# A change to a kernel

A Trainium2 kernel in raw Bass. Each change is traced through the code before it is run; then its result is given, and at the end why.

## The inputs

From the reference program:

~~~python
kernel_name = 'mk_seq_postln_d1_jaxref_r8_4daf74'
~~~

The reference program's inputs, by name, type and shape:

~~~text
L0_attn_x: float32 [16, 256, 128]
L0_attn_w_norm_in: float32 [128]
L0_attn_conv_w: float32 [128, 4]
L0_attn_conv_b: float32 [128]
L0_attn_wq: float32 [128, 512]
L0_attn_wk: float32 [128, 512]
L0_attn_wv: float32 [128, 1024]
L0_attn_w_out: float32 [1024, 128]
L0_attn_w_spike: float32 [128, 512]
L0_attn_w_au: float32 [128, 64]
L0_attn_b_au: float32 [64]
L0_attn_w_ad: float32 [64, 512]
L0_attn_b_ad: float32 [512]
L0_attn_alpha_spike: float32 [1, 8, 64]
L0_attn_w_beta: float32 [128, 8]
L0_attn_b_beta: float32 [8]
L0_attn_beta_spike: float32 [1, 8, 64]
L0_attn_w_hn: float32 [8, 128]
L0_attn_w_u1: float32 [128, 64]
L0_attn_b_u1: float32 [64]
L0_attn_w_u2: float32 [64, 128]
L0_attn_b_u2: float32 [128]
L0_attn_w_ffn: float32 [128]
L0_attn_w_ff1: float32 [128, 512]
L0_attn_w_ff3: float32 [128, 512]
L0_attn_w_ff2: float32 [512, 128]
L0_ffn_centroids: float32 [8, 128]
L0_ffn_ln_g: float32 [8, 128]
L0_ffn_ln_b: float32 [8, 128]
L0_ffn_w1: float32 [8, 512, 128]
L0_ffn_b1: float32 [8, 512]
L0_ffn_w2: float32 [8, 128, 512]
L0_ffn_b2: float32 [8, 128]
~~~

## The kernel

This version passes the check below. Parts that the changes do not touch are left out, as marked.

~~~python
from contextlib import ExitStack
import concourse.bass as bass
from concourse import mybir
F32 = mybir.dt.float32
BF16 = mybir.dt.bfloat16
I32 = mybir.dt.int32
ALU = mybir.AluOpType
ACT = mybir.ActivationFunctionType
AX = mybir.AxisListType
P = 128
NB, NT, D = 16, 256, 128
H, DK, DV = 8, 64, 128
HP = H // 2
CH = 32
# ... lines 15 to 17 left out
GB = P // CH
UN = HP * NG * 2
R = 64
FF = 512
FT = FF // P
E = 8
# ... lines 24 to 30 left out
TILES = 2 * NG
EXP_LOG_SET = 6
STEPS = HP + 3
PACES = 2 + CH // 4
KEEP_WARM = 2
# ... lines 36 to 44 stand in the diff
RW = 2 * D + 2
ZFILL = 16
class Signal:
    def __init__(self, sem, per, start=0):
        self.sem, self.per, self.start = sem, per, start
    def at(self, c, n, back=0):
        return c.loop * self.per + (n + self.start + (c.plus - back) * self.per)
class Bank:
    def __init__(self, tensor, full, drained, fills):
        self.t, self.fills = tensor, list(fills)
        self.full = Signal(full, len(self.fills))
        self.drained = Signal(drained, len(self.fills), 1)
    def filled(self, c, fill, back=0):
        return self.full.at(c, self.fills.index(fill) + 1, back)
    def emptied(self, c, fill, back=0):
        return self.drained.at(c, self.fills.index(fill) + 1, back)
# ... lines 61 to 64 left out
        other.t, other.fills, other.full, other.drained = tensor, self.fills, self.full, self.drained
# ... lines 66 to 81 left out
def later(c):
    return looped(c) or c.plus > 0
# ... lines 84 to 86 left out
def build(nc, a, out):
    top = ExitStack()
    with top:
        sem = lambda name: top.enter_context(nc.semaphore(name))
        kept = lambda name, shape, dt=F32: top.enter_context(nc.sbuf_tensor(name, shape, dt))
        ctx = ExitStack()
        sb = lambda name, shape, dt=F32: ctx.enter_context(nc.sbuf_tensor(name, shape, dt))
        slot_d = nc.dram_tensor("slot_d", (E * SLOTS, RW), F32, kind="Internal").ap()
# ... lines 95 to 99 left out
        sb = lambda name, shape, dt=F32: ctx.enter_context(nc.sbuf_tensor(name, shape, dt))
# ... lines 101 to 112 left out
        self.ones, self.before = sb("ones", [P, P], BF16), sb("before", [P, P], BF16)
# ... lines 114 to 140 left out
        self.rows, self.ranks = bank("head_rows", ["ff"]), bank("head_ranks", ["rank"])
# ... lines 142 to 144 left out
        other.rows, other.ranks = self.rows.on(rows), self.ranks.on(ranks)
# ... lines 146 to 158 left out
def fill(pe, c, b, name, lhs, rhs, settle, rows=P):
    pe.wait_ge(b.drained.sem, b.freed(c, name))
    settle()
    pe.matmul(b.t[0:rows, :], lhs, rhs, start=True, stop=True).then_inc(b.full.sem, 1)
def head_on_tensor(pe, c, w, stage, settle=lambda: None):
# ... lines 164 to 177 left out
    if stage == "ff":
        pe.wait_ge(w.rows.drained.sem, w.rows.freed(c, "ff"))
        pe.wait_ge(hd.hid_ready.sem, hd.hid_ready.at(c, 2 * FT))
        pe.wait_ge(hd.xsum_ready.sem, hd.xsum_ready.at(c, 1))
        settle()
        for g in range(NG):
            rows = slice(P * g, P * g + P)
# ... lines 185 to 187 left out
        m.then_inc(w.rows.full.sem, 1)
# ... lines 189 to 195 left out
    if stage == "aff":
        pe.wait_ge(w.a.drained.sem, w.a.emptied(c, "xt"))
# ... lines 198 to 211 left out
def head_on_scalar(act, c, w, stage):
    hd = w.hd
    if stage == "tu":
        act.wait_ge(w.a.drained.sem, w.a.emptied(c, "u1"))
# ... lines 216 to 219 left out
    if stage == "rs":
# ... lines 221 to 224 left out
        act.wait_ge(w.a.drained.sem, w.a.emptied(c, "ms"))
# ... lines 226 to 243 left out
def head_on_vector(dve, c, w, stage, settle=lambda: None):
    hd = w.hd
    wide = lambda t: t.unsqueeze(2).broadcast_to([P, NG, E])
    if stage == "zu":
        dve.wait_ge(w.a.full.sem, w.a.filled(c, "u1"))
        dve.tensor_scalar(w.zu, w.a.t[0:R, :], 0.5, hd.bu1[:, 0:1], ALU.mult, ALU.add).then_inc(w.a.drained.sem, 1)
# ... lines 250 to 365 left out
def attention(nc, a, hd, slot_d, zeroed, ctx, sb, sem):
    a_d = nc.dram_tensor("a_d", (GB, CH, UN, CH), F32, kind="Internal").ap()
    u_d = nc.dram_tensor("u_d", (GB, NG, H, CH, CH), F32, kind="Internal").ap()
# ... lines 369 to 419 left out
    ub = sb("ub", [P, 2, 8, P])
    nv, r, w = sb("nv", [P, 4, DV]), sb("r", [P, 4, DV]), sb("w", [P, 4, DV])
# ... lines 422 to 427 left out
    psum = [ctx.enter_context(nc.psum_tensor(f"ps{i}", [P, 512], F32)) for i in range(8)]
# ... lines 429 to 443 left out
    bp = bank(2, "pred", of_pairs("kend") + predictions)
    bw = bank(3, "write", of_pairs("q") + of_tiles("w"))
    by = bank(4, "read", of_pairs("k") + reads)
    bv = bank(5, "value", values_turned)
# ... lines 448 to 459 left out
    s_conv, s_basic, s_cleared = sem("conv_const_loaded"), sem("first_constants_made"), sem("big_buffers_cleared")
# ... lines 461 to 482 left out
    u_stored = sig("u_stored", 16)
    ub_loaded = [sig(f"ub_loaded{j}", 128) for j in range(2)]
# ... lines 485 to 518 left out
    def _(sp_e):
# ... lines 520 to 527 left out
        for n, part in enumerate(slot_d.rearrange("(n r p) d -> n p r d", n=ZFILL, p=P)):
            first_row = empty[:, tiles * n:tiles * n + RW]
            rows = bass.AP(first_row.tensor, first_row.offset, [first_row.ap[0], [1, tiles], [1, RW]])
            sp_e.dma_start(part, rows).then_inc(zeroed, 16)
# ... lines 532 to 534 left out
        def body(c, nxt, last):
# ... lines 536 to 546 left out
            if later(c):
                sp_e.wait_ge(tri_done.sem, tri_done.at(c, 1, 1))
            for b4 in range(GB):
                sp_e.dma_start(na[CH * b4:CH * b4 + CH, :, :],
                               a_d[b4].rearrange("i u j -> u i j")).then_inc(na_loaded.sem, 16)
            sp_e.wait_ge(tri_done.sem, tri_done.at(c, 1))
            settle(c)
            if later(c):
                for j in range(2):
                    sp_e.wait_ge(ub_loaded[j].sem, ub_loaded[j].at(c, 128, 1))
            sp_e.dma_start(u_d.rearrange("b g h c i -> (b g h) (c i)"),
                           tu.rearrange("p c i -> p (c i)")).then_inc(u_stored.sem, 16)
            sp_e.wait_ge(u_stored.sem, u_stored.at(c, 16))
            settle(c)
            for g in range(NG):
                if g >= 2:
# ... lines 563 to 569 stand in the diff
        iterations(sp_e, lambda c: None, body)
    @block.gpsimd
    def _(pool):
        pool.dma_start(xt[:, :], a["xT"][0]).then_inc(x_loaded.sem, 16)
        for b in front_banks + main_banks + [bn, hd.a, hd.b, hd.rows, hd.ranks]:
# ... lines 575 to 577 left out
        pool.memset(meanw[:, :], 1.0 / D).then_inc(s_basic, 1)
        pool.memset(eps_t[:, :], EPS).then_inc(s_basic, 1)
        pool.memset(empty[:, 0:ROW_ID], 0.0).then_inc(empty_made, 1)
        pool.iota(empty[:, ROW_ID:].bitcast(I32), [[P, E * NT32]], base=NTOK, channel_multiplier=1).then_inc(empty_made, 1)
# ... lines 582 to 585 left out
        pool.iota(hd.region[:, :], [[SLOTS, E]], base=0, channel_multiplier=0,
# ... lines 587 to 617 left out
        def keep_h(c, now):
            if later(c):
                pool.wait_ge(bv.full.sem, bv.filled(c, f"v{TILES - 1}", 1))
# ... lines 621 to 623 left out
        def body(c, nxt, last):
# ... lines 625 to 637 left out
            for j in range(2):
                pool.wait_ge(bd[j].full.sem, bd[j].filled(c, f"d{TILES - 3}"))
# ... lines 640 to 661 left out
    def _(act):
        load_exp_log_table(nc, act)
        def square_x(f):
            if later(f):
# ... lines 666 to 668 left out
        def rsqrt_x(f):
# ... lines 670 to 672 left out
            act.wait_ge(b.drained.sem, b.emptied(f, "ms"))
            act.activation(rstd[:, :], rstd[:, :], ACT.Exp, scale=-0.5).then_inc(rstd_ready.sem, 1)
        def tokens(f):
            act.wait_ge(conv_step.sem, conv_step.at(f, 4))
            if later(f):
                act.wait_ge(au_ready.sem, au_ready.at(f, 1, 1))
            act.activation(tz[:, :], cacc.rearrange("p b t -> p (b t)"), ACT.Tanh).then_inc(tz_ready.sem, 1)
        def low_rank(f):
# ... lines 681 to 690 stand in the diff
                               scale=2.0).then_inc(b.drained.sem, 1)
        def decays(f, step):
            if step < 3:
                for p in ((0,), (1, 2), (3,))[step]:
                    x = mem[:, p, :, :].rearrange("p b t -> p (b t)")
                    act.wait_ge(xa_ready.sem, xa_ready.at(f, p + 1))
                    act.activation(x, x, ACT.Exp, scale=-1.0).then_inc(e1_ready.sem, 1)
            if step == 5:
                b = bank_of[f"cnt{HP - 1}"]
                act.wait_ge(b.drained.sem, b.emptied(f, f"cnt{HP - 1}"))
                x = mem[:, :, :, :].rearrange("p a b t -> p (a b t)")
                act.activation(x, x, ACT.Ln, bias=1.0).then_inc(l_ready.sem, 1)
                act.wait_ge(beta_step.sem, beta_step.at(f, 3))
                act.activation(beta[:, :], logit[:, :], ACT.Exp, scale=-1.0).then_inc(beta_step.sem, 1)
        def keys(c, p):
            s = p % 2
            if p >= 2 or later(c):
                act.wait_ge(kend_ready.sem, kend_ready.at(c, p - 1))
            if p == 0 and later(c):
                act.wait_ge(u_stored.sem, u_stored.at(c, 16, 1))
# ... lines 711 to 714 left out
        def squares(c, p):
            for j, name in ((0, "k"), (1, "q")):
# ... lines 717 to 719 left out
                elif later(c):
                    act.wait_ge(bd[j].full.sem, bd[j].filled(c, f"d{TILES - 1}", 1))
# ... lines 722 to 755 left out
        def ends_turned(c, p):
            b = bank_of[f"kend{p}"]
            act.wait_ge(b.full.sem, b.filled(c, f"kend{p}"))
            if p == 0 and later(c):
                for j in range(2):
                    act.wait_ge(bd[j].full.sem, bd[j].filled(c, f"d{TILES - 1}", 1))
            act.activation(kend_t[:, :, p, :], b.t[:, :].rearrange("p (g k) -> p g k", g=NG),
                           ACT.Copy).then_inc(b.drained.sem, 1)
        def body(c, nxt, last):
# ... lines 765 to 785 left out
            act.wait_ge(bn.drained.sem, bn.emptied(c, "ss"))
            act.sem_inc(norm_step.sem, 1)
            act.activation(sqn[:, :, :], sqn[:, :, :], ACT.Exp, scale=0.5).then_inc(norm_step.sem, 1)
            if nxt:
# ... lines 790 to 801 stand in the diff
                head_on_scalar(act, last, room, "rs")
                for t in range(FT):
                    head_on_scalar(act, last, room, t)
                load_exp_log_table(nc, act)
                for stage in ("rstd0", "xt", "rstd1"):
# ... lines 807 to 812 stand in the diff
                if last and i == 1:
                    head_on_scalar(act, last, room, "ea")
                if i < TILES:
                    act.wait_ge(bw.full.sem, bw.filled(c, f"w{i}"))
# ... lines 817 to 819 left out
                    act.activation(w[:, :, :].rearrange("p h v -> p (h v)"), bw.t[:, :],
                                   ACT.Copy).then_inc(bw.drained.sem, 1)
                if i % 2 and 2 < i < TILES:
                    projected(c, i // 2 - 1, last)
                if nxt and i == TILES - 1:
                    factors(nxt, 0, (0,))
                if i % 2 == 0 and 0 < i < TILES:
                    read_rstd(c, i // 2 - 1)
                if i < TILES:
# ... lines 829 to 835 left out
                if nxt and i + 1 < STEPS:
                    decays(nxt, i + 1)
                if i % 2 == 0 and 0 < i < TILES:
# ... lines 839 to 845 left out
        def first(c):
            square_x(c)
            act.wait_ge(s_basic, 4)
            rsqrt_x(c)
            act.wait_ge(s_const, n_const)
            act.activation(sumblk[:, :], sumblk_f, ACT.Copy).then_inc(s_zero, 1)
# ... lines 852 to 858 stand in the diff
                           ACT.Copy).then_inc(s_cleared, 1)
            act.activation(ub[:, :, :, :].rearrange("p a h v -> p (a h v)"), zero(2 * 8 * P),
                           ACT.Copy).then_inc(s_cleared, 1)
            for step in range(STEPS):
                decays(c, step)
# ... lines 864 to 866 left out
    def _(pe):
# ... lines 868 to 888 left out
        def decays(f, step):
            for p in ((0, 1), (2,), (3,), (), (), ())[step] if step < HP + 2 else ():
                b = bank_of[f"ab{p}"]
                if p == 0:
                    pe.wait_ge(au_ready.sem, au_ready.at(f, 1))
                pe.wait_ge(b.drained.sem, b.freed(f, f"ab{p}"))
                settle(f)
                pe.matmul(b.t[:, :], wad[:, P * p:P * p + P], au[:, :], start=True, stop=True).then_inc(b.full.sem, 1)
            for p in ((0,), (), (1,), (2,), (3,), ())[step] if step < HP + 2 else ():
                b = bank_of[f"cnt{p}"]
                if p == 0:
                    pe.wait_ge(sp_ready.sem, sp_ready.at(f, 1))
                pe.wait_ge(b.drained.sem, b.freed(f, f"cnt{p}"))
                settle(f)
                pe.matmul(b.t[:, :], sumblk[:, :], sp[:, p, :], start=True, stop=True).then_inc(b.full.sem, 1)
            if step == HP + 1:
                b = bank_of["beta"]
                pe.wait_ge(b.drained.sem, b.freed(f, "beta"))
                settle(f)
                units = b.t[:, 0:4 * UN].rearrange("p (a g n) -> p a g n", a=HP, g=NG)
                lin = b.t[:, 4 * UN:5 * UN].rearrange("p (a g h) -> p a g h", a=HP, g=NG)
                for g in range(NG):
                    for p in range(HP):
                        pe.matmul(units[:, p, g, :], sp[:, p, P * g:P * g + P], bsel[:, p, :], start=True, stop=True)
                for g in range(NG):
                    m = pe.matmul(lin[:, :, g, :], h[:, P * g:P * g + P],
                                  wbeta[:, :].rearrange("p (a h) -> p a h", h=2), start=True, stop=True)
                m.then_inc(b.full.sem, 1)
# ... lines 917 to 922 left out
        def squares(c, p):
            for j, name in enumerate("kq"):
                first, last = p == 0 and j == 0, p == HP - 1 and j == 1
                b = bank_of[f"{name}{p}"]
                pe.wait_ge(b.drained.sem, b.emptied(c, f"{name}{p}"))
                if first:
                    pe.wait_ge(bn.drained.sem, bn.freed(c, "ss"))
                    pe.wait_ge(front_banks[1].drained.sem, front_banks[1].emptied(c, f"cnt{HP - 1}"))
# ... lines 931 to 936 left out
        def leaves(c, p, runs):
# ... lines 938 to 942 left out
            for h2 in range(2):
                rows = slice(DK * h2, DK * h2 + DK)
# ... lines 945 to 955 left out
        def crosses(c, p, runs):
# ... lines 957 to 962 left out
            for h2 in range(2):
                rows = slice(DK * h2, DK * h2 + DK)
# ... lines 965 to 978 left out
        def predict(c, i, runs):
            g, q = i // 2, i % 2
            pe.wait_ge(bp.drained.sem, bp.freed(c, f"p{i}"))
            if i == 0:
                pe.wait_ge(kend_ready.sem, kend_ready.at(c, HP))
            if later(c):
                for j in range(2):
                    pe.wait_ge(bd[j].drained.sem, bd[j].emptied(c, f"d{i}", 1))
            settle(c)
            for hq in (0, 2, 1, 3):
                hp, h2 = 2 * q + hq // 2, hq % 2
                rows = slice(DK * h2, DK * h2 + DK)
# ... lines 991 to 998 left out
            m.then_inc(bp.full.sem, 1)
        def values(c, i):
# ... lines 1001 to 1003 left out
            pe.wait_ge(bv.drained.sem, bv.freed(c, f"v{i}"))
            settle(c)
            pe.matmul(bv.t[:, :], hv[:, P * g:P * g + P], wv[:, 512 * q:512 * q + 512],
                      start=True, stop=True).then_inc(bv.full.sem, 1)
# ... lines 1008 to 1016 left out
        def project(c, g):
            for q in range(2):
                b = bank_of[f"t{2 * g + q}"]
                pe.wait_ge(b.drained.sem, b.emptied(c, f"t{2 * g + q}"))
# ... lines 1021 to 1034 left out
        def body(c, nxt, last):
            runs = Count()
            if before(last):
                pe.wait_ge(hd.ranks.drained.sem, hd.ranks.emptied(before(last), "rank"))
# ... lines 1039 to 1057 left out
            if nxt:
                pe.wait_ge(bn.drained.sem, bn.emptied(c, "ss"))
# ... lines 1060 to 1068 left out
            pe.wait_ge(bw.drained.sem, bw.freed(c, "w0"))
# ... lines 1070 to 1079 left out
            for i in range(TILES + 1):
                g, q = i // 2, i % 2
                if i < TILES:
# ... lines 1083 to 1086 left out
                    if last and i == 5:
                        f = nxt if nxt else c
                        pe.wait_ge(front_banks[1].drained.sem, front_banks[1].emptied(f, f"cnt{HP - 1}"))
                        head_on_tensor(pe, last, room, "rank", lambda: settle(c))
                    pe.wait_ge(bp.drained.sem, bp.emptied(c, f"p{i}"))
                    if q == 0:
                        pe.wait_ge(ub_loaded[g % 2].sem, ub_loaded[g % 2].at(c, 64 * (g // 2) + 64))
                    pe.wait_ge(bw.drained.sem, bw.freed(c, f"w{i}"))
# ... lines 1095 to 1098 left out
                    m.then_inc(bw.full.sem, 1)
# ... lines 1100 to 1103 left out
                    pe.wait_ge(bw.drained.sem, bw.emptied(c, f"w{i}"))
                    pe.wait_ge(by.drained.sem, by.freed(c, f"y{i}"))
                    if last and i == 0:
                        pe.wait_ge(hd.rows.drained.sem, hd.rows.emptied(last, "ff"))
                    settle(c)
                    for hq in range(4):
                        hp, h2, cols = 2 * q + hq // 2, hq % 2, slice(DV * hq, DV * hq + DV)
# ... lines 1111 to 1116 left out
                    for hq in (0, 2, 1, 3):
                        hp, rows = 2 * q + hq // 2, slice(DK * (hq % 2), DK * (hq % 2) + DK)
                        cols = slice(DV * hq, DV * hq + DV)
# ... lines 1120 to 1129 left out
                    if last and i == 0:
                        pe.wait_ge(hd.a.drained.sem, hd.a.emptied(last, "xt"))
                        pe.wait_ge(hd.b.drained.sem, hd.b.emptied(last, "aff"))
                    settle(c)
                    for half in range(2):
# ... lines 1135 to 1137 left out
                        for j in range(2):
                            for h2 in range(2):
                                for x in range(2):
                                    b4, o = 2 * half + x, DV * (2 * half + j)
# ... lines 1142 to 1159 left out
        def late():
            pe.wait_ge(s_cleared, 2)
# ... lines 1162 to 1168 left out
    def _(dve):
# ... lines 1170 to 1172 left out
        def convolve(f):
# ... lines 1174 to 1183 left out
            dve.tensor_scalar(cacc, hn[:, :, 0:CH], convw[:, 0:1], convb[:, 0:1], ALU.mult,
                              ALU.add).then_inc(conv_step.sem, 1)
            for k in range(1, 4):
                dve.wait_ge(conv_step.sem, conv_step.at(f, k))
                dve.scalar_tensor_tensor(out=cacc, in0=hn[:, :, k:k + CH], scalar=convw[:, k:k + 1],
                                         in1=cacc, op0=ALU.mult, op1=ALU.add).then_inc(conv_step.sem, 1)
        def silu_tokens(f):
# ... lines 1191 to 1195 left out
            dve.scalar_tensor_tensor(out=h[:, :], in0=tz[:, :], scalar=1.0,
                                     in1=cacc.rearrange("p b t -> p (b t)"),
                                     op0=ALU.add, op1=ALU.mult).then_inc(h_ready.sem, 1)
        def low_rank(f):
            b = bank_of["au"]
            dve.wait_ge(b.full.sem, b.filled(f, "au"))
            dve.tensor_scalar(zau[:, :], b.t[0:R, :], 0.5, bau[:, 0:1], ALU.mult, ALU.add).then_inc(b.drained.sem, 1)
        def silu_low_rank(f):
            dve.wait_ge(tau_ready.sem, tau_ready.at(f, 1))
            dve.scalar_tensor_tensor(out=au[0:R, :], in0=tau, scalar=1.0, in1=zau[:, :],
                                     op0=ALU.add, op1=ALU.mult).then_inc(au_ready.sem, 1)
        def driven(f):
            for p in range(HP):
                b = bank_of[f"sd{p}"]
                dve.wait_ge(b.drained.sem, b.emptied(f, f"sd{p}"))
        def membrane(n):
            t = n // 2
            now = mem[:, :, :, t].rearrange("p a b -> p (a b)")
            last = carry[:, :] if t == 0 else mem[:, :, :, t - 1].rearrange("p a b -> p (a b)")
            if n:
                dve.wait_ge(rec_step, n)
            if n % 2 == 0:
                dve.scalar_tensor_tensor(out=residue[:, :], in0=last, scalar=THR2, in1=last,
                                         op0=ALU.is_gt, op1=ALU.subtract).then_inc(rec_step, 1)
            else:
                dve.scalar_tensor_tensor(out=now, in0=residue[:, :], scalar=-DECAY, in1=now,
                                         op0=ALU.mult, op1=ALU.add).then_inc(rec_step, 1)
        def alpha_input(f, p):
            x = mem[:, p, :, :].rearrange("p b t -> p (b t)")
            b = bank_of[f"ab{p}"]
            dve.wait_ge(b.full.sem, b.filled(f, f"ab{p}"))
            dve.scalar_tensor_tensor(out=x, in0=sp[:, p, :], scalar=aspike[:, p:p + 1], in1=b.t[:, :],
# ... lines 1228 to 1234 stand in the diff
                dve.tensor_copy(carry[:, :], mem[:, :, :, CH - 1].rearrange("p a b -> p (a b)"))
                dve.tensor_scalar(sp[:, :, :].rearrange("p a n -> p (a n)"),
                                  mem[:, :, :, :].rearrange("p a b t -> p (a b t)"), THR2, None,
# ... lines 1238 to 1243 stand in the diff
                if p + 2 < HP:
                    alpha_input(f, p + 2)
                x = mem[:, p, :, :].rearrange("p b t -> p (b t)")
# ... lines 1247 to 1252 left out
            if step == HP + 1:
# ... lines 1254 to 1256 left out
                dve.wait_ge(b.drained.sem, b.emptied(f, "beta"))
                dve.tensor_reduce(logit[:, :], s4[:, :, 0:3], AX.X, ALU.add).then_inc(beta_step.sem, 1)
                dve.wait_ge(beta_step.sem, beta_step.at(f, 1))
                dve.tensor_tensor(logit[:, :], logit[:, :], stat[:, 4 * UN:5 * UN], ALU.add).then_inc(beta_step.sem, 1)
                dve.wait_ge(beta_step.sem, beta_step.at(f, 2))
                logit4 = logit[:, :].rearrange("p (a g h) -> p a g h", a=HP, g=NG)
                dve.tensor_tensor(logit4, logit4, bbeta[:, :, :].unsqueeze(2).broadcast_to([P, HP, NG, 2]),
                                  ALU.add).then_inc(beta_step.sem, 1)
            if step == HP + 2:
                dve.wait_ge(beta_step.sem, beta_step.at(f, 4))
                dve.tensor_scalar(beta[:, :], beta[:, :], 1.0, None, ALU.add).then_inc(beta_step.sem, 1)
# ... lines 1268 to 1290 left out
        def cross_products(c, p):
# ... lines 1292 to 1301 left out
            if p == 0 and later(c):
                dve.wait_ge(by.full.sem, by.filled(c, f"y{TILES - 1}", 1))
            g3 = mem[:, p, :, :].rearrange("p b t -> p (b t)")
            dve.tensor_tensor(kq_start[:, p, :, :], kq[:, s, :, :], both(g3), ALU.mult)
            if p == 0 and later(c):
                for j in range(2):
                    dve.wait_ge(bd[j].drained.sem, bd[j].emptied(c, f"d{TILES - 1}", 1))
# ... lines 1309 to 1319 left out
        def mask_cross(c, p):
            b = bank_of[f"leaf{p}"]
            dve.wait_ge(b.drained.sem, b.emptied(c, f"leaf{p}"))
# ... lines 1323 to 1325 left out
            for n in range(2):
                o = abp[:, :, BLK * n + LEAF:BLK * n + BLK]
                dve.scalar_tensor_tensor(
                    out=o, in0=b.t[:, 0:256].rearrange("p (x n i) -> p x n i", n=2, i=LEAF)[:, :, n, :],
                    scalar=rowmask[:, n:n + 1], in1=o, op0=ALU.mult, op1=ALU.add).then_inc(cross_step.sem, 1)
            dve.wait_ge(cross_step.sem, cross_step.at(c, 2 * p + 2))
            dve.scalar_tensor_tensor(
                out=abp[:, :, BLK:CH], in0=b.t[:, 256:512].rearrange("p (x i) -> p x i", i=BLK),
                scalar=rowmask[:, 2:3], in1=abp[:, :, BLK:CH], op0=ALU.mult, op1=ALU.add).then_inc(b.drained.sem, 1)
# ... lines 1335 to 1339 left out
        def scale_read(c, g):
# ... lines 1341 to 1343 left out
            dve.tensor_tensor(ysb[:, g % 2, :, :], ysb[:, g % 2, :, :],
                              yr[:, :].unsqueeze(2).broadcast_to([P, H, DV]), ALU.mult).then_inc(yn_ready.sem, 1)
        def unit_rows_of(c, p):
            b = bank_of[f"cross{p}"]
            dve.wait_ge(b.drained.sem, b.emptied(c, f"cross{p}"))
            a3 = ab[:, p, 0, :, :]
            dve.tensor_tensor(a3, a3, eye[:, :].unsqueeze(1).broadcast_to([P, 8, CH]), ALU.add).then_inc(ab_ready.sem, 1)
            dve.wait_ge(ab_ready.sem, ab_ready.at(c, p + 1))
            if p == 2 and later(c):
                dve.wait_ge(ysum_step.sem, ysum_step.at(c, TILES, 1))
            dve.transpose(unit_rows[p], a3.rearrange("p u i -> p (u i)")).then_inc(turn_ready.sem, 1)
        def norms(c):
            dve.wait_ge(norm_step.sem, norm_step.at(c, 2))
            dve.tensor_scalar(nrm[:, :, :], sqn[:, :, :], EPS, None, ALU.add).then_inc(norm_step.sem, 1)
# ... lines 1358 to 1363 left out
            dve.tensor_scalar(q2[:, :], sqn[:, 1, :], 1.0 / DV, None, ALU.mult).then_inc(norm_step.sem, 1)
            dve.wait_ge(norm_step.sem, norm_step.at(c, 7))
        def scaled_rows(c, p):
            dve.wait_ge(turn_ready.sem, turn_ready.at(c, p + 1))
            ca4 = ca.rearrange("p (g u j) -> p g u j", g=NG, u=H)
            dve.tensor_tensor(ca4[:, :, 2 * p:2 * p + 2, :],
                              unit_rows[p].rearrange("p (g h j) -> p g h j", g=NG, h=2),
                              cvec[:, 8 * p:8 * p + 8].rearrange("p (g h) -> p g h", h=2).unsqueeze(3)
                              .broadcast_to([P, NG, 2, CH]), ALU.mult).then_inc(ca_ready.sem, 1)
        def solve(c, nxt, last):
            stages = {0: "y1", 5: "h2", 8: 0, 11: 1, 15: 2, 19: 3, 25: "stat0", 27: "xl", 28: "stat1", 30: "xh"}
            rest = [n for n in range(2 * CH)] if nxt else []
# ... lines 1376 to 1379 left out
                dve.wait_ge(b.full.sem, b.filled(c, f"kend{HP - 1}"))
                head_on_vector(dve, last, room, "zu")
            if nxt:
# ... lines 1383 to 1394 stand in the diff
                dve.wait_ge(tri_step, 2 * j + 1)
                dve.tensor_tensor(prod, tu[:, 0:n, j:j + 1].broadcast_to([P, n, m]),
                                  na[:, j + 1:CH, j].unsqueeze(1).broadcast_to([P, n, m]),
                                  ALU.mult).then_inc(tri_step, 1)
                if rest:
                    membrane(rest.pop(0))
                dve.wait_ge(tri_step, 2 * j + 2)
                i = dve.tensor_tensor(tu[:, 0:n, j + 1:CH], tu[:, 0:n, j + 1:CH], prod, ALU.subtract)
                i.then_inc(tri_step if j < CH - 2 else tri_done.sem, 1)
                if rest:
                    membrane(rest.pop(0))
# ... lines 1406 to 1409 left out
            for n in rest:
                membrane(n)
            dve.wait_ge(tri_step, 2 * CH - 2)
            dve.sem_clear(tri_step)
        def values(c, i):
            g, q = i // 2, i % 2
            dve.wait_ge(bv.full.sem, bv.filled(c, f"v{i}"))
            if i == 0:
                dve.wait_ge(tri_done.sem, tri_done.at(c, 1))
            if i:
                dve.wait_ge(bp.drained.sem, bp.emptied(c, f"p{i - 1}"))
            elif later(c):
                dve.wait_ge(bp.drained.sem, bp.emptied(c, f"p{TILES - 1}", 1))
            dve.tensor_tensor(nv[:, :, :].rearrange("p (a h) v -> p a h v", h=2),
# ... lines 1424 to 1429 stand in the diff
            if last:
                scale_read(last, NG - 1)
            cross_products(c, 0)
# ... lines 1433 to 1451 left out
                low_rank(nxt)
            solve(c, nxt, last)
            values(c, 0)
# ... lines 1455 to 1472 stand in the diff
                    n = i - 1
                    for j in range(2):
                        dve.wait_ge(bd[j].full.sem, bd[j].filled(c, f"d{n}"))
                        for x in range(4):
                            hp, b = 2 * (n % 2) + x % 2, GB * (n // 2) + j + 2 * (x // 2)
                            k = dve.scalar_tensor_tensor(
                                out=state[:, hp, b, :], in0=state[:, hp, b, :], scalar=gam[:, hp, b:b + 1],
                                in1=bd[j].t[:, DV * x:DV * x + DV], op0=ALU.mult, op1=ALU.add)
                        k.then_inc(bd[j].drained.sem, 1)
                    dve.wait_ge(by.drained.sem, by.emptied(c, f"y{n}"))
                    dve.tensor_reduce(yss[:, 4 * (n % 2):4 * (n % 2) + 4], ysq[:, :, :], AX.X,
                                      ALU.add).then_inc(ysum_step.sem, 1)
                if i and q == 0:
                    sum_read(c, g - 1)
                    if i < TILES:
# ... lines 1488 to 1492 left out
        def make_constants():
# ... lines 1494 to 1499 left out
            for n in range(3):
                if n:
                    dve.wait_ge(bsel_step, 4 * n)
                for rows, col in halves:
                    dve.tensor_copy(bsel[rows, :, col + n], bspike[rows, :]).then_inc(bsel_step, 1)
                dve.wait_ge(bsel_step, 4 * n + 2)
                for rows, col in halves:
                    dve.tensor_tensor(bspike[rows, :], bspike[rows, :], bsel[rows, :, col + n],
                                      ALU.subtract).then_inc(bsel_step, 1)
# ... lines 1509 to 1511 left out
        def first(c):
# ... lines 1513 to 1524 left out
            for n in range(2 * CH):
                membrane(n)
            for step in range(STEPS):
                decays(c, step)
        iterations(dve, first, body, lambda c: scale_read(c, NG - 1))
def feed_forward(nc, a, hd, slot_d, zeroed, out, ctx, sb, sem):
    made_d = nc.dram_tensor("made_d", (NTOK + E * SLOTS, D), F32, kind="Internal").ap()
    ident, ones = hd.ident, hd.ones
    wall = sb("wall", [P, E, EW])
    lng, lnb = sb("lng", [P, E]), sb("lnb", [P, E])
    kilo = sb("kilo", [P, NT32])
    tile_no = sb("tile_no", [P, MT])
# ... lines 1537 to 1539 left out
    th, hid = sb("th", [P, 2, TOK]), sb("hid", [P, FT, TOK])
    held, tiles, upto = sb("held", [P, E]), sb("tiles", [P, E]), sb("upto", [P, E])
    more = sb("more", [P, E, NT32])
    past, past_n = sb("past", [P, MT, E - 1]), sb("past_n", [P, MT, E - 1])
# ... lines 1544 to 1550 stand in the diff
    back, ot = sb("back", [P, NC, NG, D]), sb("ot", [P, OB, TOK])
    psum = [ctx.enter_context(nc.psum_tensor(f"pf{i}", [P, 512], F32)) for i in range(8)]
    room = hd.put(psum[0], psum[1], psum[2], psum[3], x=x0[:, :], zu=hz[:, :], tu=ht[:, :], gate=gate[:, :], y1=y1[:, :],
                  sq=sq[:, :], rs=rs[:, :], h2=h2[:, :], th=[th[:, j, :] for j in range(2)],
                  hid=[hid[:, t, :] for t in range(FT)], xsum=xsum[:, :], xl_t=xl_t[:, :])
    bcount = Bank(psum[6], sem("count_full"), sem("count_drained"), ["n"])
    bxe, bup, bdown = psum[0:2], (psum[2:4], psum[6:8]), psum[4:6]
# ... lines 1558 to 1560 left out
    turned_in, xe_ready, wbuf_ready = sem("turned_in"), sem("xe_ready"), sem("wbuf_ready")
    up_half, up_full, hm_ready, down_full = sem("up_half"), sem("up_full"), sem("hm_ready"), sem("down_full")
    z_ready, v_ready, stt_ready, mvt_ready = sem("z_ready"), sem("v_ready"), sem("stt_ready"), sem("mvt_ready")
    rlog_ready, rst_ready, vn_ready = sem("row_log_ready"), sem("tail_row_rstd_ready"), sem("vn_ready")
    made_stored = [sem(f"made_stored{j}") for j in range(YB)]
# ... lines 1566 to 1576 stand in the diff
    block = ctx.enter_context(nc.Block())
    @block.sync
    def _(sp):
        sp.dma_start(x0[:, :], a["xT"][NC - 1]).then_inc(hd.x_loaded.sem, 16)
        for dst, src in expert_loads:
# ... lines 1582 to 1584 left out
        rows = slot_d.rearrange("(n p) d -> n p d", p=P)
        for i in range(MT):
            n = sp.value_load(tile_ri[0:1, i:i + 1], min_val=0, max_val=E * NT32 - 1)
# ... lines 1588 to 1590 left out
            sp.dma_start(xin[:, i % XIN, :], rows[n]).then_inc(xin_loaded[i % XIN], 16)
        for j in range(YB):
            sp.wait_ge(made_stored[j], 16 * ((MT + YB - 1 - j) // YB))
# ... lines 1594 to 1617 left out
    def _(act):
# ... lines 1619 to 1627 left out
        def turn_in(i):
            act.wait_ge(turned_in, i + 1)
            act.wait_ge(wbuf_ready, i + 1)
            if i >= 2:
                act.wait_ge(up_full, i - 1)
            w = wbuf[:, i % WB, :]
            act.activation(xe[:, i % 2, :], bxe[i % 2][:, 0:P], ACT.Identity, bias=w[:, EG + 1:EG + 2],
                           scale=w[:, EG:EG + 1]).then_inc(xe_ready, 1)
        def row_rstd(i):
            act.wait_ge(mvt_ready, i + 1)
            if i >= 2:
                act.wait_ge(vn_ready, i - 1)
            act.activation(rst[:, i % 2, :], mvt[:, i % 2, 1:2], ACT.Ln, bias=ln_eps_t[:, 0:1]).then_inc(rlog_ready, 1)
            act.wait_ge(rlog_ready, i + 1)
# ... lines 1642 to 1651 stand in the diff
                if t % 2 == 0:
                    act.wait_ge((up_half, up_full)[t // 2], i + 1)
                m = act.activation(hm[:, i % 2, t, :], bup[t // 2][i % 2][:, P * (t % 2):P * (t % 2) + P], ACT.Relu,
                                   bias=wbuf[:, i % WB, EB1 + t:EB1 + t + 1])
            m.then_inc(hm_ready, 1)
        row_rstd(MT - 2)
        row_rstd(MT - 1)
# ... lines 1659 to 1664 left out
    def _(pe):
# ... lines 1666 to 1668 left out
        pe.matmul(bcount.t[:, 0:E], ones[:, :], hd.sum_b[:, NG, :], start=True, stop=True).then_inc(bcount.full.sem, 1)
        pe.wait_ge(table_ready, 2)
        pe.wait_ge(s_experts, n_experts)
        def turn_in(i):
            pe.wait_ge(xin_loaded[i % XIN], 16 * (i // XIN + 1))
            if i >= 2:
                pe.wait_ge(xe_ready, i - 1)
            pe.transpose(bxe[i % 2][:, 0:P], xin[:, i % XIN, 0:D], ident[:, :]).then_inc(turned_in, 1)
        def up(i):
            pe.wait_ge(xe_ready, i + 1)
            if i >= 2:
                pe.wait_ge(hm_ready, i - 1)
            for t in range(FT):
                m = pe.matmul(bup[t // 2][i % 2][:, P * (t % 2):P * (t % 2) + P], wbuf[:, i % WB, P * t:P * t + P], xe[:, i % 2, :],
                              start=True, stop=True)
# ... lines 1684 to 1705 stand in the diff
            pe.wait_ge(xin_loaded[k], 16 * (tiles_of[k] + 1))
            if k >= OB:
                pe.wait_ge(ot_ready[k % 2], (k - OB) // 2 + 1)
# ... lines 1709 to 1712 left out
    def _(dve):
# ... lines 1714 to 1717 left out
        step = Count()
        def chained(i):
            i.then_inc(table_step, step.next())
        def settled():
            dve.wait_ge(table_step, step.n)
# ... lines 1723 to 1742 left out
        chained(dve.tensor_copy(tile_ei[:, :], tile_e[:, :]))
        chained(dve.tensor_reduce(tile_r[:, :], past_n[:, :, :], AX.X, ALU.add))
        settled()
        chained(dve.tensor_tensor(tile_r[:, :], tile_no[:, :], tile_r[:, :], ALU.subtract))
# ... lines 1747 to 1749 left out
        chained(dve.scalar_tensor_tensor(out=tile_ri[:, :], in0=tile_e[:, :], scalar=float(NT32), in1=tile_r[:, :],
                                         op0=ALU.mult, op1=ALU.add))
# ... lines 1752 to 1755 left out
        dve.tensor_copy(wall[:, :, EG], lng[:, :]).then_inc(s_scales, 1)
        dve.tensor_copy(wall[:, :, EG + 1], lnb[:, :]).then_inc(s_scales, 1)
        dve.wait_ge(s_scales, 2)
# ... lines 1759 to 1771 stand in the diff
                                     in1=s[:, D:2 * D], op0=ALU.mult, op1=ALU.add).then_inc(v_ready, 1)
        def row_stats(i):
            dve.wait_ge(v_ready, i + 1)
# ... lines 1775 to 1779 left out
        def row_norm(i):
# ... lines 1781 to 1783 left out
            dve.tensor_scalar(vn[:, i % YB, :], v[:, i % 2, :], mvt[:, i % 2, 0:1], rst[:, i % 2, :], ALU.subtract,
# ... lines 1785 to 1787 left out
        for i in range(MT):
# ... lines 1789 to 1805 left out
def _layouts(i):
# ... lines 1807 to 1810 left out
    pairs = lambda x: con(x.reshape(HP, P).T)
# ... lines 1812 to 1852 left out
~~~

## The check

Each version is built for the chip and then run in the instruction-level simulator with its race detector on. The run must end, and the outputs must be finite and agree with the reference within bounds. A version can fail by a data race, a semaphore race, a deadlock, NaN or inf, wrong values, a read of memory that it has not written, or a refusal by the build. The simulator fills memory that was never written with NaN and refuses most reads of bytes that still belong to an earlier tile. The race detector takes semaphore waits and drains, with what follows from them, as order. Queue order serves between TensorE's matmuls and transposes, except in the row-tile case below; on another engine it does not order a compute instruction's write after an earlier compute instruction's read, whatever the distance. It also counts as data races, when nothing orders them, two engines on one PSUM bank and 32-partition quadrant, reads included; two matmuls from different row tiles of one tiling mode into one bank and quadrant; and two Pool instructions in which different Q7 cores both read or both write the same 16 partitions, the cores being counted from each operand's start partition. A wait on an engine's compute instruction covers its earlier compute instructions. Most reads of SBUF or PSUM bytes last written under another tensor's name are refused, padding included.

## Change 1, to the kernel above

~~~diff
--- before.py
+++ after.py
@@ -36,9 +36,11 @@
 NT32 = NB * NT // P
 MT = NT32 + E - 1
 SLOTS = NT32 * P
-EB1, EB2 = 2 * FF, 2 * FF + FT
-EG = EB2 + D
-EW = EG + 2
+EB1 = FF
+EG = EB1 + FT
+EB2 = EG + 2
+EW2 = EB2 + D
+EW = EW2 + FF
 XIN, WB, YB, OB = 8, 4, 3, 4
 NTOK = NB * NT
 ROW_GATE, ROW_ID = 2 * D, 2 * D + 1
@@ -563,7 +565,7 @@
                     sp_e.wait_ge(by.full.sem, by.filled(c, f"y{2 * (g - 2) + 1}"))
                 elif later(c):
                     sp_e.wait_ge(by.full.sem, by.filled(c, f"y{TILES - 3 + 2 * g}", 1))
-                for b4 in range(GB):
+                for b4 in range(GB if g else GB // 2):
                     rows, cols = slice(CH * b4, CH * b4 + CH), slice(CH * b4, CH * b4 + CH)
                     sp_e.dma_start(ub[rows, g % 2, :, cols],
                                    u_d[b4, g].rearrange("h c i -> c h i")).then_inc(ub_loaded[g % 2].sem, 16)
@@ -681,10 +683,16 @@
             b = bank_of["au"]
             act.wait_ge(b.drained.sem, b.emptied(f, "au"))
             act.activation(tau, zau[:, :], ACT.Tanh).then_inc(tau_ready.sem, 1)
-        def drives(f):
-            if later(f):
+        def inverse_loads(c):
+            act.wait_ge(u_stored.sem, u_stored.at(c, 16))
+            for b4 in range(GB // 2, GB):
+                rows, cols = slice(CH * b4, CH * b4 + CH), slice(CH * b4, CH * b4 + CH)
+                act.dma_start(ub[rows, 0, :, cols],
+                              u_d[b4, 0].rearrange("h c i -> c h i")).then_inc(ub_loaded[0].sem, 16)
+        def drives(f, pairs):
+            if later(f) and 0 in pairs:
                 act.wait_ge(kend_ready.sem, kend_ready.at(f, HP, 1))
-            for p in range(HP):
+            for p in pairs:
                 b = bank_of[f"sd{p}"]
                 act.wait_ge(b.full.sem, b.filled(f, f"sd{p}"))
                 act.activation(mem[:, p, :, :].rearrange("p b t -> p (b t)"), b.t[:, :], ACT.Copy,
@@ -790,12 +798,13 @@
                 tokens(nxt)
             ends_turned(c, HP - 1)
             if nxt:
+                drives(nxt, (0,))
                 low_rank(nxt)
             if last:
                 act.wait_ge(kend_ready.sem, kend_ready.at(c, HP))
                 head_on_scalar(act, last, room, "tu")
             if nxt:
-                drives(nxt)
+                drives(nxt, range(1, HP))
             if last:
                 head_on_scalar(act, last, room, "gate")
                 load_exp_log_table(nc, act)
@@ -807,6 +816,9 @@
                     head_on_scalar(act, last, room, stage)
             elif nxt:
                 load_exp_log_table(nc, act)
+            if not later(c):
+                act.wait_ge(s_cleared, 3)
+            inverse_loads(c)
             if nxt:
                 decays(nxt, 0)
             for i in range(TILES + 1):
@@ -852,7 +864,7 @@
             act.wait_ge(s_zero, n_made)
             tokens(c)
             low_rank(c)
-            drives(c)
+            drives(c, range(HP))
             load_exp_log_table(nc, act)
             zero = lambda n: step0[:, 0, 0:1].broadcast_to([P, n])
             act.activation(state[:, :, :, :].rearrange("p a b v -> p (a b v)"), zero(HP * NB * DV),
@@ -1228,7 +1240,7 @@
                                      op0=ALU.mult, op1=ALU.add).then_inc(b.drained.sem, 1)
             dve.wait_ge(b.drained.sem, b.emptied(f, f"ab{p}"))
             dve.tensor_scalar(x, x, -LMAX, None, ALU.max).then_inc(xa_ready.sem, 1)
-        def decays(f, step):
+        def decays(f, step, between=lambda: None):
             if step == 0:
                 dve.wait_ge(rec_step, 2 * CH)
                 dve.sem_clear(rec_step)
@@ -1238,6 +1250,7 @@
                                   ALU.is_gt).then_inc(sp_ready.sem, 1)
                 dve.wait_ge(sp_ready.sem, sp_ready.at(f, 1))
                 alpha_input(f, 0)
+                between()
                 alpha_input(f, 1)
             if 1 <= step <= HP:
                 p = step - 1
@@ -1383,12 +1396,14 @@
                 silu_low_rank(nxt)
             if last:
                 head_on_vector(dve, last, room, "u1")
+            if nxt:
+                driven(nxt)
+                for n in range(8):
+                    membrane(rest.pop(0))
             dve.wait_ge(na_loaded.sem, na_loaded.at(c, 64))
             dve.wait_ge(tu_cleared.sem, tu_cleared.at(c, 1))
             diag = lambda t: t.rearrange("p i j -> p (i j)")[:, 0:CH * CH:CH + 1]
             dve.tensor_copy(diag(tu), diag(na)).then_inc(tri_step, 1)
-            if nxt:
-                driven(nxt)
             for j in range(CH - 1):
                 n, m = j + 1, CH - 1 - j
                 prod = tmp[:, 0:n * m].rearrange("p (c i) -> p c i", i=m)
@@ -1424,6 +1439,15 @@
                               bv.t[:, :].rearrange("p (a h v) -> p a h v", h=2, v=DV),
                               quad(nrm[:, 0, :], g, q).unsqueeze(3).broadcast_to([P, 2, 2, DV]),
                               ALU.mult).then_inc(bv.drained.sem, 1)
+        def difference(c, i):
+            if i:
+                dve.wait_ge(bw.full.sem, bw.filled(c, f"w{i - 1}"))
+            elif later(c):
+                dve.wait_ge(bw.full.sem, bw.filled(c, f"w{TILES - 1}", 1))
+            dve.wait_ge(bv.drained.sem, bv.emptied(c, f"v{i}"))
+            dve.wait_ge(bp.full.sem, bp.filled(c, f"p{i}"))
+            dve.tensor_tensor(r[:, :, :], nv[:, :, :], bp.t[:, :].rearrange("p (h v) -> p h v", v=DV),
+                              ALU.subtract).then_inc(bp.drained.sem, 1)
         routing = {1: "pick", 2: "sums", 3: "gates", 6: "slots"}
         def body(c, nxt, last):
             leaf_products(c, 0)
@@ -1455,18 +1479,14 @@
             if last:
                 head_on_vector(dve, last, room, "aff")
             if nxt:
-                decays(nxt, 0)
+                decays(nxt, 0, lambda: difference(c, 0))
+            else:
+                difference(c, 0)
             for i in range(TILES + 1):
                 g, q = i // 2, i % 2
                 if i < TILES:
                     if i:
-                        dve.wait_ge(bw.full.sem, bw.filled(c, f"w{i - 1}"))
-                    elif later(c):
-                        dve.wait_ge(bw.full.sem, bw.filled(c, f"w{TILES - 1}", 1))
-                    dve.wait_ge(bv.drained.sem, bv.emptied(c, f"v{i}"))
-                    dve.wait_ge(bp.full.sem, bp.filled(c, f"p{i}"))
-                    dve.tensor_tensor(r[:, :, :], nv[:, :, :], bp.t[:, :].rearrange("p (h v) -> p h v", v=DV),
-                                      ALU.subtract).then_inc(bp.drained.sem, 1)
+                        difference(c, i)
                     if i + 1 < TILES:
                         values(c, i + 1)
                 if i:
@@ -1544,7 +1564,7 @@
     tile_e, tile_r = sb("tile_e", [P, MT]), sb("tile_r", [P, MT])
     tile_ei, tile_ri = sb("tile_ei", [P, MT], I32), sb("tile_ri", [P, MT], I32)
     xin = sb("xin", [P, XIN, RW])
-    wbuf = sb("wbuf", [P, WB, EW])
+    wbuf = sb("wbuf", [P, WB, EW2])
     xe, hm = sb("xe", [P, 2, P]), sb("hm", [P, 2, FT, P])
     z, v, vn = sb("z", [P, 2, D]), sb("v", [P, 2, D]), sb("vn", [P, YB, D])
     stt, mvt, rst = sb("stt", [P, 2, 6]), sb("mvt", [P, 2, 2]), sb("rst", [P, 2, 1])
@@ -1566,11 +1586,11 @@
     tiles_of = [(MT - 1 - j) // XIN + 1 for j in range(XIN)]
     vt_full, ot_ready = sem("vt_full"), [sem("ot_act_ready"), sem("ot_dve_ready")]
     stored = [sem(f"out_stored{j}") for j in range(OB)]
-    expert_loads = [(wall[:, :, EB1:EB2], a["b1"]), (wall[:, :, EB2:EG], a["b2"].unsqueeze(0).broadcast_to([P, E, D])),
+    expert_loads = [(wall[:, :, EB1:EG], a["b1"]), (wall[:, :, EB2:EW2], a["b2"].unsqueeze(0).broadcast_to([P, E, D])),
                     (lng[:, :], a["ln_g"]), (lnb[:, :], a["ln_b"])]
     for e in range(0, E, 2):
         expert_loads += [(wall[:, e:e + 2, 0:FF], a["w1"][:, e:e + 2]),
-                         (wall[:, e:e + 2, FF:2 * FF], a["w2"][:, e:e + 2].rearrange("p e t d -> p e (t d)"))]
+                         (wall[:, e:e + 2, EW2:EW], a["w2"][:, e:e + 2].rearrange("p e t d -> p e (t d)"))]
     n_experts = 16 * len(expert_loads)
     n_made = 3
     end = Chunk(0, NC - 1)
@@ -1642,10 +1662,10 @@
             act.activation(rst[:, i % 2, :], rst[:, i % 2, :], ACT.Exp, scale=-0.5).then_inc(rst_ready, 1)
         turn_in(0)
         for i in range(MT):
+            if i + 1 < MT:
+                turn_in(i + 1)
             if i >= 2:
                 row_rstd(i - 2)
-            if i + 1 < MT:
-                turn_in(i + 1)
             if i >= 2:
                 act.wait_ge(down_full, i - 1)
             for t in range(FT):
@@ -1684,22 +1704,25 @@
                 if t == 1:
                     m.then_inc(up_half, 1)
             m.then_inc(up_full, 1)
-        def down(i):
+        def down(i, e):
             pe.wait_ge(hm_ready, i + 1)
             if i >= 2:
                 pe.wait_ge(z_ready, i - 1)
             for t in range(FT):
-                m = pe.matmul(bdown[i % 2][:, 0:D], hm[:, i % 2, t, :], wbuf[:, i % WB, FF + D * t:FF + D * t + D],
+                m = pe.matmul(bdown[i % 2][:, 0:D], hm[:, i % 2, t, :], wall[:, e, EW2 + D * t:EW2 + D * t + D],
                               start=(t == 0), stop=(t == FT - 1))
             m.then_inc(down_full, 1)
+        expert = lambda i: pe.value_load(tile_ei[0:1, i:i + 1], min_val=0, max_val=E - 1)
         turn_in(0)
         for i in range(MT):
+            if i:
+                e = expert(i - 1)
             if i + 1 < MT:
                 turn_in(i + 1)
             up(i)
             if i:
-                down(i - 1)
-        down(MT - 1)
+                down(i - 1, e)
+        down(MT - 1, expert(MT - 1))
         pe.wait_ge(xe_ready, MT)
         pe.wait_ge(hm_ready, MT)
         for k in range(NC):
@@ -1759,13 +1782,14 @@
         def take_weights(i):
             e = dve.value_load(tile_ei[0:1, i:i + 1], min_val=0, max_val=E - 1)
             if i >= WB:
-                dve.wait_ge(down_full, i - WB + 1)
+                dve.wait_ge(up_full, i - WB + 1)
+                dve.wait_ge(hm_ready, i - WB + 1)
                 dve.wait_ge(z_ready, i - WB + 1)
-            dve.tensor_copy(wbuf[:, i % WB, :], wall[:, e, :]).then_inc(wbuf_ready, 1)
+            dve.tensor_copy(wbuf[:, i % WB, :], wall[:, e, 0:EW2]).then_inc(wbuf_ready, 1)
         def combine(i, between):
             s = xin[:, i % XIN, :]
             dve.wait_ge(down_full, i + 1)
-            dve.tensor_tensor(z[:, i % 2, :], bdown[i % 2][:, 0:D], wbuf[:, i % WB, EB2:EG], ALU.add).then_inc(z_ready, 1)
+            dve.tensor_tensor(z[:, i % 2, :], bdown[i % 2][:, 0:D], wbuf[:, i % WB, EB2:EW2], ALU.add).then_inc(z_ready, 1)
             between()
             dve.wait_ge(z_ready, i + 1)
             dve.scalar_tensor_tensor(out=v[:, i % 2, :], in0=z[:, i % 2, :], scalar=s[:, ROW_GATE:ROW_ID],
~~~

### Trace

1. Hunks in order.
   - Constants: EB1=512, EG=516, EB2=518, EW2=646, EW=1158.
   - SP `ub` loads: g=0 keeps b4 0,1; g≥1 keeps all four.
   - Act: new `inverse_loads` (b4 2,3 of g=0, `ub_loaded[0]`); `drives` takes pairs.
   - Act body: pair 0 of `drives` before `low_rank`; `inverse_loads` before `decays(nxt, 0)`, with a `s_cleared` 3 wait in the first chunk.
   - DVE `decays`: a `between` hook after `alpha_input(f, 0)`.
   - DVE `solve`: `driven` and eight `membrane` steps before the `na_loaded` wait.
   - DVE: `difference` factored out; number 0 runs inside `decays(nxt, 0)`.
   - Expert stage: `wbuf` narrows to 646 columns; w2 sits at `wall[:, e, 646:1158]`.
   - Act: `turn_in(i + 1)` before `row_rstd(i - 2)`.
   - PE `down` reads `wall` through a loaded register.
   - `take_weights` waits on `up_full` and `hm_ready` in place of `down_full`.

2. Column layout. Old EW = 2*512+4+128+2 = 1158; new EW = 646+512 = 1158, so `wall` is unchanged in size. Fields: w1 0:512, b1 512:516, scales 516 and 517, b2 518:646, w2 646:1158. No overlap or gap. `EG`, `EG + 1`, `EB1 + t` and `EB2:EW2` all fall inside the 646 copied columns. `wbuf` shrinks by 4*512*4 = 8192 bytes per partition. The number of loads, hence `n_experts`, is the same.

3. Who orders PE reads of w2 in `wall`? PE waits `s_experts, n_experts` before its first turn. DVE writes only columns 516 and 517 there, disjoint from w2. Nothing printed later writes w2. For t=3 the range ends at 646+512 = 1158, in bounds for e ≤ 7.

4. PE now loads `tile_ei`. DVE writes it in a chained copy before `tile_r` and `tile_ri`. PE waits `table_ready, 2` first; those increments are in unprinted lines. A DVE increment after the table and its `settled()` covers the earlier chained instructions, and SP depends on the later `tile_ri`. The register offset steps along the free dimension, dim 0 staying at 128 partitions. DVE already indexes `wall[:, e, ...]` the same way with 39 loads. That does not prove PE legality, but no rule in the Trainium skill forbids it for a matmul operand.

5. Reuse of `wbuf` slots. For i=4 the waits are `up_full` 1, `hm_ready` 1, `z_ready` 1. Readers of slot 0 are Act `turn_in(0)` (before `xe_ready`, which `up(0)` waits on), PE `up(0)` (closed by `up_full`), Act bias reads (closed by `hm_ready`), and DVE `combine(0)` (closed by `z_ready`). `down(0)` no longer reads `wbuf`. For i=38 each threshold is 35, covering tile 34. No reader is left uncovered.

6. Act reorder in the expert loop. At i=2 Act now waits `turned_in` 4 and `wbuf_ready` 4 before `row_rstd(0)`. PE `turn_in(3)` needs `xe_ready` 2, already given. `take_weights(3)` has no slot waits; the question is whether DVE issues it before a `row_norm(0)` that needs `rst_ready` 1. In the middle, `take_weights(i+1)` needs tile i-3 released, so it can be issued ahead of `row_norm(i-2)`. The DVE loop (lines 1789 to 1805) is left out; with a short lookahead this could cycle. It stays an unseen risk, with no cycle in the printed lines.

7. `ub_loaded[0]` counts. For g=0, two SP and two Act DMAs give 64; PE waits 64. SP's g=2 loads wait for `y1` full, which PE produces after that wait, so no g=2 increment can fill the 64. The total remains 128, as SP's next-chunk wait wants.

8. Does Act overwrite `ub[.., 0, ..]` while PE still reads it? Act waits only `u_stored`. SP issues that DMA after `tri_done(c)`; DVE reaches `solve(c)` after `cross_products(c, 0)`, which waits for the previous `y7` full, later on PE than its g=2 reads. Earlier slot loads are covered by SP's 128 waits before `u_stored`. For `u_d`, SP's next store waits both `ub_loaded` at 128, Act's halves included. The store-to-load read is ordered by the full 16.

9. First chunk: `s_cleared` 3. Printed increments are Act's two (`state`, `ub`), while PE waits 2. A third must come from unprinted code; if none exists Act would stop here. Lines 587 to 617, 864 and others are hidden, so its absence cannot be claimed. With any third increment the wait covers the `ub` clear.

10. Can Act's wait on `u_stored` close a cycle? `solve` with the head needs Act's gate, rs, hidden stages, rstd0, xt and rstd1; all are issued before `inverse_loads`. `decays(nxt, 0)` on Act feeds DVE only after the solve. No cycle.

11. `drives(nxt, (0,))` now writes `mem` pair 0 without the DVE `au` drain that `low_rank` supplied. Pool readers: `kend_ready` HP still guards, since 0 is in the tuple. DVE's printed pair-0 read is `cross_products(c, 0)` near the start of the body; sd0 is projected from the next tokens that `silu_tokens` makes later on DVE, and Act waits for sd0 full. Pairs 1 to 3 keep the stronger position. PE's order is partly hidden, but sd0 needs the tokens, not `tau`, so `low_rank` is not in its chain.

12. `driven` earlier on DVE: it needs Act pairs 1 to 3, placed after head `tu`. Act's `tu` needs `zu`, which DVE gives first. Act `low_rank` needs the earlier DVE drain; `silu_low_rank` then gets tau. Eight steps run n=0..7, each waiting `rec_step` n; the remaining 56 fit the 62 loop places. `carry` was written before an awaited `sp_ready`. `rec_step` still reaches 64 before its clear.

13. `difference(c, 0)` between two alpha inputs. It waits the previous `w7`, `v0` drained and `p0` full; `values(c, 0)` precedes it. `values(c, 1)` still waits `p0` drained. The risk is PE placing ab1, cnt0 before predict 0: the order in lines 1060 to 1079 is left out. Predict 0 waits for its own bank, `kend_ready` and the previous chunk's `d0` drained, so it can be early. With no `nxt`, the else branch runs it once.

14. Weighing: the printed lines yield no certain fault. Remaining risks in order of meeting are the third `s_cleared` increment, PE's order of predict 0 against ab1/cnt0, and DVE's lookahead in step 6. The riskiest new access is Act's DMA into `ub` slot 0; it is closed by `act.wait_ge(u_stored.sem, u_stored.at(c, 16))` through DVE's wait on the previous `y7`. The forecast is a pass.

Verdict before the run: it passes the check (chance of passing: 77 in 100).

### Result

The version deadlocked.

~~~text
DeadlockException: Deadlock detected!
simulate(): machine quiescent with 6 timeline(s) still parked — deadlock:
  The program has branches, so an instruction said to be still to come may never run.
  Core 0: ACT is stuck at I-592 (EventSemaphore, just before kernel.py:690): big_buffers_cleared (Sem159) is 2 and must be >= 3. Everything found on this core that adds to it has run; ACT I-471 (Activation, kernel.py:872) is the last in program order.
  Core 0: SP is stuck at I-119 (DMACopy, kernel.py:570): read_full (Sem139) is 4 and must be >= 6. PE I-2084 (Matmult, kernel.py:1137) would add 1, but comes 53 instructions after I-2026, where PE is stuck; 49 more instructions would add to it.
  Core 0: PL is stuck at I-308 (EventSemaphore, just before kernel.py:611): delta0_full (Sem143) is 4 and must be >= 10. PE I-2102 (Matmult, kernel.py:1155) would add 1, but comes 69 instructions after I-2026, where PE is stuck; 31 more instructions would add to it.
  Core 0: DVE is stuck at I-6561 (TensorScalarPtr, kernel.py:1263): e1_ready (Sem175) is 4 and must be >= 5. ACT I-596 (Activation, kernel.py:705) would add 1, but comes 3 instructions after I-592, where ACT is stuck; 7 more instructions would add to it.
  Core 0: PE is stuck at I-2026 (EventSemaphore, just before kernel.py:1109): ub_loaded0 (Sem203) is 32 and must be >= 64. ACT I-593 (DMACopy, kernel.py:690) would add 16, but comes 1 instruction after I-592, where ACT is stuck; 21 more instructions would add to it.
~~~

## Trying a fix

Step 9 of the trace names this fault. ACT stops with `big_buffers_cleared` at 2 against 3, and the message finds no further adder. The two clears of `state` and `ub` are the whole count, so the added wait must ask for 2, which still covers the `ub` clear.

~~~diff
--- before.py
+++ after.py
@@ -818,5 +818,5 @@
                 load_exp_log_table(nc, act)
             if not later(c):
-                act.wait_ge(s_cleared, 3)
+                act.wait_ge(s_cleared, 2)
             inverse_loads(c)
             if nxt:
~~~

The count of 2 is reached by `state` and then `ub`, so Act can issue both loads and `ub_loaded0` reaches 64 for PE. The wait still orders the clear of `ub` before the DMAs. The patch adds no increment or memory. What the stop may have hidden is later: reuse of `ub` across chunks, the expert loop's order of `turn_in` and `row_rstd`, and PE's indexed reads of `wall`. Those look closed on the printed lines, so a pass is likelier. Chance of passing: 77 in 100.

The patched version passed the check.

The run confirms that 2 is reachable and that no later fault was hidden, the risks named in the forecast included; the patched version was not run on a chip. The forecast called those risks closed on the printed lines, which was too much for the order of `turn_in` and `row_rstd`: it rests on DVE's loop in lines 1789 to 1805, which are left out. There only the run settles it. The patch cures the fault and gives up no part of the change: the `ub` loads still follow the clear. The same wait could stand in Act's `first`, after the `ub` clear, where it would hold Act earlier. That variant was not run.

## Why change 1 failed

A wait for a count above the sum of all increments never passes. The rule follows from the code's count and the message. Before the change no printed line of Act issued a DMA into `ub` or waited on the count of the clears; the only printed wait on them was PE's, for 2. The Trainium skill's page on debugging hangs names unsatisfiable semaphore waits as a cause of kernel hangs, so a chip would hang too (not run).

The trace in hindsight. Step 9 met the fault and let it go: "A third must come from unprinted code". It assumed a hidden increment because some lines are left out. The printed lines argued strongly against that: two `then_inc(s_cleared, 1)` in `first`, on the large buffers its name describes, and `pe.wait_ge(s_cleared, 2)`. Had another engine added a third with no order to these, PE's 2 could have been met by `state` plus the third before the `ub` clear was done, the kind of wait the checker calls a semaphore race, in a kernel that passed. The diff added no increment beside its new threshold.

Step 14 listed this risk first, in order of meeting, yet forecast a pass. Step 10's claim that no cycle closes holds, but a missing increment needs no cycle. The risks left open in steps 6 and 13 did not stop the patched version, which has the same order there.

To carry over. When a change adds a wait on an existing one-time semaphore, add up its printed increments and compare the new threshold with the other waits on it. A threshold above both, with any increments that the change adds counted in, points to a hang.
